# A change to a kernel

A Trainium2 kernel in raw Bass. Each change is traced through the code before it is run; then its result is given, and at the end why.

## The inputs

From the reference program:

~~~python
kernel_name = 'mk_flamingo_gated_d1_seqx_r8_055a3b'
~~~

The reference program's inputs, by name, type and shape:

~~~text
x: float32 [4, 256, 256]
ctx_2048: float32 [4, 256, 256]
g_xattn: float32 [1]
g_ffn: float32 [1]
L0_xattn_ln_w: float32 [256]
L0_xattn_ln_b: float32 [256]
L0_xattn_wq: float32 [2048, 256]
L0_xattn_wq_scale: float32 []
L0_xattn_q_in_scale: float32 [256]
L0_xattn_wqx: float32 [2048, 256]
L0_xattn_wqx_scale: float32 []
L0_xattn_qx_in_scale: float32 [256]
L0_xattn_wk: float32 [1024, 256]
L0_xattn_wk_scale: float32 []
L0_xattn_k_in_scale: float32 [256]
L0_xattn_wv: float32 [1024, 256]
L0_xattn_wv_scale: float32 []
L0_xattn_v_in_scale: float32 [256]
L0_xattn_w_kv_x: float32 [2048, 256]
L0_xattn_qln_w: float32 [128]
L0_xattn_qln_b: float32 [128]
L0_xattn_kln_w: float32 [128]
L0_xattn_kln_b: float32 [128]
L0_xattn_qxln_w: float32 [128]
L0_xattn_qxln_b: float32 [128]
L0_xattn_kxln_w: float32 [128]
L0_xattn_kxln_b: float32 [128]
L0_xattn_wproj: float32 [256, 4096]
L0_xattn_proj_w_scale: float32 []
L0_xattn_proj_in_scale: float32 []
L0_xattn_proj_smooth: float32 [4096]
L0_ffn_w_gate: float32 [256, 8]
L0_ffn_w1: float32 [8, 256, 512]
L0_ffn_w3: float32 [8, 256, 512]
L0_ffn_w2: float32 [8, 512, 256]
~~~

## The kernel

This version passes the check below. Parts that the changes do not touch are left out, as marked.

~~~python
from collections import namedtuple
from contextlib import ExitStack
import concourse.bass as bass
from concourse import mybir
P = 128
F32, F32R = mybir.dt.float32, mybir.dt.float32r
BF16, F16, I16 = mybir.dt.bfloat16, mybir.dt.float16, mybir.dt.int16
ALU = mybir.AluOpType
ACT = mybir.ActivationFunctionType
AX = mybir.AxisListType.X
EPS = 1e-5
FP8_MAX = 448.0
GRID = 2.0 ** -8
CLIP = FP8_MAX * GRID
ROUND7 = 1.5 * 2.0 ** 23 * 2.0 ** 7
ROWS = 1.5 * 2.0 ** 23 * P
C_LNW, C_LNB, C_INS, C_HLN, C_SMOOTH, C_SCAL = 0, 2, 4, 12, 20, 52
N_COLS = 60
S_WQ, S_WQX, S_WK, S_WV, S_PROJ, S_PIN, S_GX, S_GF = range(8)
# ... lines 20 to 28 stand in the diff
    KT = H // P
    ST = S // P
    D = P
    G = 8
    BLK = 8 * D
    NC_C = 6
    HC = 2 * S
    es = ExitStack()
    with es:
        def sb(name, shape, dt=F32):
            return es.enter_context(nc.sbuf_tensor(name, shape, dt))
        def sem(name):
# ... lines 41 to 46 stand in the diff
        stat6 = sb("stat6", [P, NT, 6])
        mv = sb("mv", [P, NT, 2])
        lnr = sb("lnr", [P, NT])
        ln_mr = sb("ln_mr", [P, NT])
        in_scale = sb("in_scale", [P, 8])
# ... lines 52 to 60 stand in the diff
        x1_mv = sb("x1_mv", [P, NT, 2])
        x1_rstd = sb("x1_rstd", [P, NT])
# ... lines 63 to 71 stand in the diff
        rstd = sb("rstd", [P, ST, 8])
        shared = sb("shared", [P, 2 * 2 * S + 3 * HC])
        qk = shared[:, 2 * 2 * S:]
        ctx_raw = shared[:, 0:KT * T].rearrange("p (k t) -> p k t", k=KT)
        qk_hi = sb("qk_hi", [P, 2, 3 * HC], F32R)
        qk_lo = sb("qk_lo", [P, 2, 3 * HC], F32R)
        v_hi = sb("v_hi", [P, B, ST, 2 * D], F32R)
        v_lo = sb("v_lo", [P, B, ST, 2 * D], F32R)
        nmax = sb("nmax", [P, 2, 2])
        psumm = sb("psumm", [P, 2, 2])
        rsum = sb("rsum", [P, 2, 2])
        probs = shared[:, 0:2 * 2 * S].rearrange("p (s t) -> p s t", s=2)
        pt_hi = sb("pt_hi", [P, ST * 2, S], F32R)
        pt_lo = sb("pt_lo", [P, ST * 2, S], F32R)
        y_bf = sb("y_bf", [P, 2, 2 * S], BF16)
        y16 = sb("y16", [P, 2, 2 * S], F16)
        cq = sb("cq", [P, 2, 2, 2 * S], F32R)
        gate = sb("gate", [P, 4])
        pj_a, pj_b = bank("pj_a"), bank("pj_b")
        s_bank = [bank("s_0"), bank("s_1")]
        t_bank = [bank("t_0"), route.bank]
        o_bank, acc_bank = bank("o_bank"), bank("acc_bank")
        cols_loaded = sem("cols_loaded")
        x_loaded = [sem(f"x_loaded_{c}") for c in range(3)]
# ... lines 96 to 106 left out
        pj_done, stats_ready, var_eps, rstd_ready, normq_done, normkv_done = (
            sem("pj_done"), sem("stats_ready"), sem("var_eps"), sem("rstd_ready"),
# ... lines 109 to 117 left out
        out_done, acc_read = sem("out_done"), sem("acc_read")
# ... lines 119 to 126 left out
        U = B * G
        pt_bank, hd_bank = t_bank
        E = route.gate_w.shape[2]
        T_LANE, T_BEFORE = firsts[0], firsts[-1]
        xnT = [start[:, b * KT * S:(b + 1) * KT * S].rearrange("p (k t) -> p k t", k=KT) for b in range(B)]
# ... lines 132 to 134 left out
        def input_tile(n):
            c = min(n // 8, 2)
            i, w = n - 8 * c, (chunks[c][1] - chunks[c][0]) * P
            typ, k = (i // KT, i % KT) if c < 2 else (i % 4, i // 4)
            if c < 2:
                return c, typ * KT + k, t_bank[c][:, k * w:(k + 1) * w], homes[c].bitcast(BF16)[:, i * w:(i + 1) * w]
            return c, typ * KT + k, t_bank[k][:], (y_bf, y16)[i % 2][:, i // 2 % 2, :].bitcast(BF16)
        def input_part(m):
            c = min(m // 4, 2)
            t = slice(chunks[c][0] * P, chunks[c][1] * P)
            if c < 2:
                h = homes[c][:, m % 4 * HC // 2:(m % 4 + 1) * HC // 2]
                return 2 * m + 2, h.bitcast(BF16), h.bitcast(F16), xq[:, m % 4, :, t]
            i = m - 8
            h = (y_bf, y16)[i % 2][:, i // 2 % 2, :]
            return 17 + i, h.bitcast(BF16), h.bitcast(F16), xq[:, i % 4, i // 4:i // 4 + 1, t]
        def above(value, least):
            return not isinstance(value, int) or value > least
        def below(unit):
            return not isinstance(unit, int) or unit < U
# ... lines 155 to 157 left out
        block = es.enter_context(nc.Block())
        def steps(step):
            for u in range(1, U):
                step(u // B, u // B % 2, u % B)
        @block.sync
        def _(sp):
# ... lines 164 to 166 left out
            def load_w(g):
                for blk, src, at, n in ((0, wq_v, g * 2 * D, 2), (2, wq_v, g * 2 * D + 2 * G * D, 2),
                                        (4, wq_v, g * D + 4 * G * D, 1), (7, wq_v, g * D + 5 * G * D, 1),
                                        (5, wkv_v, g * D, 1), (6, wkv_v, g * D + G * D, 1)):
                    sp.dma_start(w_raw[:, :, blk * D:(blk + n) * D],
                                 src[:, :, bass.ds(at, n * D)]).then_inc(w_loaded, 16)
            def load_wp(g):
                for a in range(2):
                    sp.dma_start(wp_raw[:, 2 * a:2 * a + 2, :],
                                 wp_v[:, bass.ds(g * 2 + a * 2 * G, 2), :]).then_inc(wp_loaded, 16)
            def load_x(c):
                t = slice(*chunks[c])
                sp.dma_start(acc[:, t], x.rearrange("b (s p) h -> p (b s) h", p=P)[:, t]).then_inc(x_loaded[c], 16)
            def load_ctx(c):
                t = slice(chunks[c][0] * P, chunks[c][1] * P)
                sp.dma_start(ctx_raw[:, :, t], ctxT.rearrange("(k p) t -> p k t", p=P)[:, :, t]).then_inc(ctx_loaded[c], 16)
            load_x(0)
            sp.dma_start(col[:], cols).then_inc(cols_loaded, 16)
            sp.dma_start(ident[:], eye).then_inc(cols_loaded, 16)
            load_x(1)
            load_w(0)
            load_ctx(0)
            load_ctx(1)
            load_x(2)
            load_ctx(2)
            load_wp(0)
            with sp.Fori(1, G) as g:
                sp.wait_ge(w_ready, g)
                sp.sem_inc(sync_gate, 1)
                load_w(g)
                sp.wait_ge(wp_ready, g)
                sp.sem_inc(sync_gate, 1)
                load_wp(g)
            sp.dma_start(route.gate_w[:], w_gate.rearrange("(k p) e -> p k e", p=P)).then_inc(route.gw_loaded, 16)
# ... lines 201 to 212 stand in the diff
                n = 2 * v + st if free is None else free
                t0 = (b * ST + st) * P
                if above(n, 0):
                    pe.wait_ge(normq_done, n)
                for typ, c0 in ((0, 0), (1, 2 * D)):
                    for i, (k, part) in enumerate(((0, 0), (0, 1), (1, 0), (1, 1))):
                        m = pe.matmul(to[:, c0:c0 + 2 * D], xq[:, typ, k, t0:t0 + P],
                                      w_ring[:, par, part, k, c0:c0 + 2 * D], start=i == 0, stop=i == 3)
                m.then_inc(pj_done, 1)
            def project_kv(v, par, b, st, to=pj_b, free=None):
                n = 2 * v + st if free is None else free
                t0 = (b * ST + st) * P
                if above(n, 0):
                    pe.wait_ge(normkv_done, n)
                for typ, c0, o0 in ((2, 4 * D, 0), (3, 7 * D, 3 * D)):
                    for i, (k, part) in enumerate(((0, 0), (0, 1), (1, 0), (1, 1))):
                        pe.matmul(to[:, o0:o0 + D], xq[:, typ, k, t0:t0 + P],
                                  w_ring[:, par, part, k, c0:c0 + D], start=i == 0, stop=i == 3)
                trio = [(k, c, part) for k in range(KT) for c, part in ((ctx_hi, 0), (ctx_hi, 1), (ctx_lo, 0))]
                for i, (k, c, part) in enumerate(trio):
                    m = pe.matmul(to[:, D:3 * D], c[:, k, t0:t0 + P], w_ring[:, par, part, k, 5 * D:7 * D],
                                  start=i == 0, stop=i == len(trio) - 1)
                m.then_inc(pj_done, 1)
            def scores(u, b, a, st):
# ... lines 237 to 245 left out
                for h in range(2):
                    qc = a * HC + h * S + st * P
                    for i, (l, r) in enumerate(((qk_hi, qk_hi), (qk_hi, qk_lo), (qk_lo, qk_hi))):
# ... lines 249 to 251 left out
            def turn_probs(u, a, st):
# ... lines 253 to 256 left out
                for kt in range(ST):
                    for h in range(2):
                        c = (kt * 2 + h) * P
                        m = pe.transpose(pt_bank[:, c:c + P], probs[:, st, h * S + kt * P:h * S + (kt + 1) * P], ident[:])
                m.then_inc(pt_done, 1)
            def turn_heads(u, b, i, to=hd_bank):
# ... lines 263 to 266 left out
                for j, blk in enumerate(((0, 1), (4, 5), (2, 3))[i]):
                    for st in range(ST):
                        c = (j * ST + st) * P
                        m = pe.transpose(to[:, c:c + P], qn[:, b % 2, st, blk * D:(blk + 1) * D], ident[:])
                m.then_inc(tq_done, 1)
            def values(u, b, a):
# ... lines 273 to 277 left out
                for i, (kt, l, r) in enumerate(trio):
# ... lines 279 to 282 left out
            def out_project(g, par, b, u, st):
# ... lines 284 to 290 left out
                for a in range(2):
                    for h in range(2):
                        for part in range(2):
                            m = pe.matmul(acc_bank[:, st * H:(st + 1) * H],
                                          cq[:, b % 2, a, h * S + st * P:h * S + (st + 1) * P],
                                          wp_ring[:, par, part, 2 * a + h, :], start=n == 0, stop=n == 7)
                            n += 1
                if st == ST - 1:
                    m.then_inc(out_done, 1)
            def turn_input(c):
# ... lines 301 to 303 left out
                for k in range(KT):
                    for j, t in enumerate(range(*chunks[c])):
                        to = t_bank[c][:, (k * 2 + j) * P:(k * 2 + j + 1) * P] if c < 2 else t_bank[k][:, j * P:(j + 1) * P]
                        m = pe.transpose(to, acc[:, t, k * P:(k + 1) * P], ident[:])
# ... lines 308 to 386 left out
            turn_probs(U - 1, 1, 0)
            out_project(G - 1, 1, B - 2, U - 2, 1)
            turn_probs(U - 1, 1, 1)
            values(U - 1, B - 1, 1)
            def turn_hat(b):
# ... lines 392 to 395 left out
                for k in range(KT):
                    for st in range(ST):
                        c = (k * ST + st) * P
                        m = pe.transpose(to[:, c:c + P], acc[:, b * ST + st, k * P:(k + 1) * P], ident[:])
                m.then_inc(xnt_turned, 1)
            def logits(b):
                pe.wait_ge(xnt_ready, b + 1)
                for st in range(ST):
                    t = b * ST + st
                    for k in range(KT):
                        m = pe.matmul(route.bank[:, t * E:(t + 1) * E], xnT[b][:, k, st * P:(st + 1) * P], route.gate_w[:, k, :],
                                      start=k == 0, stop=k == KT - 1)
# ... lines 408 to 416 left out
            for st in range(ST):
                out_project(G - 1, 1, B - 1, U - 1, st)
            turn_hat(2)
            pe.wait_ge(aff_done, 3 * U)
            pe.wait_ge(route.gw_loaded, 32)
# ... lines 422 to 425 left out
            pe.wait_ge(route.tables_cast, 3)
# ... lines 427 to 434 left out
            pe.matmul(route.bank[:, 2 * NT * E:(2 * NT + 1) * E], route.ones[:], route.bias[:],
                      start=False, stop=True).then_inc(route.ranked, 1)
        @block.scalar
        def _(act):
            def square_q(v, st, src=pj_a):
                act.wait_ge(pj_done, 2 * (2 * v + st) + 1)
# ... lines 441 to 443 left out
            def square_kv(v, b, st, src=pj_b):
                act.wait_ge(pj_done, 2 * (2 * v + st) + 2)
# ... lines 446 to 450 left out
                act.copy(v_hi[:, b, st, :], src[:, 2 * D:4 * D]).then_inc(stats_ready, 1)
# ... lines 452 to 460 left out
            def probs_hi(u, a, st):
                act.wait_ge(pt_done, 4 * u + 2 * a + st + 1)
                act.copy(pt_hi[:, :, st * P:(st + 1) * P],
                         pt_bank[:].rearrange("p (n s) -> p n s", n=4)).then_inc(pthi_done, 1)
            def affine(u, i, src=hd_bank):
                act.wait_ge(tq_done, 3 * u + i + 1)
                at = (0, 2 * HC, HC)[i]
                for w, c0, n in (((0, 0, HC),), ((2, 0, S), (3, S, S)), ((1, 0, HC),))[i]:
                    m = act.activation(qk[:, at + c0:at + c0 + n], src[:, c0:c0 + n], ACT.Identity,
                                       scale=head_w[:, 2 * w:2 * w + 1], bias=head_w[:, 2 * w + 1:2 * w + 2])
                m.then_inc(aff_done, 1)
            def smooth(g, u, a):
                n = 2 * u + a
                act.wait_ge(pv_done, n + 1)
                if not isinstance(n, int):
                    act.sem_inc(act_gate, 1)
                if above(n, 1):
                    act.wait_ge(clip_done, n - 1)
                    if not isinstance(n, int):
                        act.sem_inc(act_gate, 1)
                for h in range(2):
                    m = act.activation(y_bf[:, a, h * S:(h + 1) * S], o_bank[:, h * S:(h + 1) * S], ACT.Copy,
                                       scale=inv_smooth[:, bass.ds(g * 2 + a * 16 + h, 1)])
                m.then_inc(o_read, 1)
            def weights_hi(g, par, c):
# ... lines 486 to 489 left out
                if c == 0 and g > 1:
                    act.wait_ge(pj_done, 16 * (g - 1))
                k, c0 = c // 2, (c % 2) * BLK // 2
                act.copy(w_ring[:, par, 0, k, c0:c0 + BLK // 2], w_raw[:, k, c0:c0 + BLK // 2]).then_inc(w_hi_done, 1)
            act.wait_ge(cols_loaded, 32)
            act.activation(gate[:, 0:1], col[:, C_SCAL + S_GX:C_SCAL + S_GX + 1], ACT.Tanh).then_inc(gated, 1)
            act.activation(route.fgate[:], col[:, C_SCAL + S_GF:C_SCAL + S_GF + 1], ACT.Tanh).then_inc(route.f_gated, 1)
# ... lines 497 to 503 left out
            def split_ctx(c):
                act.wait_ge(ctx_loaded[c], 16)
                t = slice(chunks[c][0] * P, chunks[c][1] * P)
                act.copy(ctx_hi[:, :, t], ctx_raw[:, :, t]).then_inc(ctx_hi_done, 1)
# ... lines 508 to 529 left out
            for t in range(*chunks[2]):
                m = act.activation(acc[:, t, :], acc[:, t, :], ACT.Identity, scale=lnr[:, t:t + 1], bias=ln_mr[:, t:t + 1])
# ... lines 532 to 594 left out
            act.wait_ge(route.gw_loaded, 32)
            act.copy(route.before[:], route.table[:, T_BEFORE:T_BEFORE + P]).then_inc(route.tables_cast, 1)
            probs_hi(U - 1, 1, 0)
            probs_hi(U - 1, 1, 1)
            smooth(G - 1, U - 1, 1)
            def hat_copy(b):
                act.wait_ge(xnt_turned, b + 1)
                act.copy(xnT[b].rearrange("p k t -> p (k t)"), (pj_a, pj_b)[b % 2][:]).then_inc(xnt_ready, 1)
# ... lines 603 to 613 left out
        def _(dve):
# ... lines 615 to 659 left out
            def accumulate(u, b):
                dve.wait_ge(out_done, u + 1)
                a = acc[:, b * ST:(b + 1) * ST, :].rearrange("p s h -> p (s h)")
# ... lines 663 to 666 left out
            def x1_tiles(b):
# ... lines 668 to 670 left out
                dve.wait_ge(acc_read, U - B + b + 1)
                for t in tiles:
                    dve.scalar_tensor_tensor(x1[:, t, :], acc[:, t, :], attn_gate[:, 0:1], x1[:, t, :],
# ... lines 674 to 680 left out
            def x1_normalise(b):
                dve.wait_ge(x1_rstd_ready, b + 1)
                for t in range(b * ST, (b + 1) * ST):
                    dve.tensor_scalar(acc[:, t, :], x1[:, t, :], x1_mv[:, t, 0:1], x1_rstd[:, t:t + 1],
                                      ALU.subtract, ALU.mult).then_inc(row_norm, 1)
            def sum_weights(g, k):
# ... lines 687 to 689 left out
                dve.wait_ge(w_summed, KT * g + (1 - k if g == 0 else k) + 1)
                dve.tensor_scalar(w_mean[:, k], w_sum[:, k], -1.0 / D, None, ALU.mult).then_inc(w_meaned, 1)
            def centre_weights(g, k, blocks):
                dve.wait_ge(w_meaned, KT * g + (1 - k if g == 0 else k) + 1)
# ... lines 694 to 701 left out
            def weights_lo(g, par, c):
                dve.wait_ge(w_hi_done, 4 * g + ((c + 2) % 4 if g == 0 else c) + 1)
                k, c0 = c // 2, (c % 2) * BLK // 2
                m = dve.tensor_tensor(w_ring[:, par, 1, k, c0:c0 + BLK // 2], w_raw[:, k, c0:c0 + BLK // 2],
                                      w_ring[:, par, 0, k, c0:c0 + BLK // 2].bitcast(F32), ALU.subtract)
                if c == (1 if g == 0 else 3):
                    m.then_inc(w_ready, 1)
            def row_stats(c):
                tiles = range(*chunks[c])
                dve.wait_ge(x_loaded[c], 16)
                for t in tiles:
                    dve.bn_stats(stat6[:, t, :], acc[:, t, :]).then_inc(ln_chain, 1)
# ... lines 714 to 717 left out
            def row_normalise(c):
                dve.wait_ge(ln_rstd, c + 1)
                for t in range(*chunks[c]):
                    m = dve.tensor_scalar(acc[:, t, :], acc[:, t, :], mv[:, t, 0:1], lnr[:, t:t + 1], ALU.subtract, ALU.mult)
                m.then_inc(z_ready, 1)
            def clip_in(m):
                tiles, y, to, _ = input_part(m)
# ... lines 725 to 736 left out
            def ctx_rest(c):
                dve.wait_ge(ctx_hi_done, c + 1)
                t = slice(chunks[c][0] * P, chunks[c][1] * P)
                dve.tensor_tensor(ctx_lo[:, :, t], ctx_raw[:, :, t], ctx_hi[:, :, t].bitcast(F32),
                                  ALU.subtract).then_inc(ctx_split, 1)
            dve.memset(route.ones[:], 1.0).then_inc(route.tables_cast, 1)
            dve.memset(route.bias[:], (P - 1) / 2.0 / P).then_inc(route.tables_cast, 1)
# ... lines 744 to 754 left out
            for i in range(4):
                v = inv_in[:, i * KT:(i + 1) * KT]
                dve.scalar_tensor_tensor(in_scale[:, i * KT:(i + 1) * KT], v, GRID, col[:, C_LNW:C_LNW + KT], ALU.mult, ALU.mult)
                m = dve.scalar_tensor_tensor(in_shift[:, i * KT:(i + 1) * KT], v, GRID, col[:, C_LNB:C_LNB + KT],
# ... lines 759 to 763 left out
            for i, blks in enumerate(((0, 1), (2, 3), (4,), (7,))):
                for n in blks:
                    m = dve.tensor_tensor(w_scale[:, :, n], col[:, C_INS + i * KT:C_INS + (i + 1) * KT],
                                          col[:, C_SCAL + i:C_SCAL + i + 1].broadcast_to([P, KT]), ALU.mult)
# ... lines 768 to 807 left out
            for k in range(KT):
# ... lines 809 to 827 left out
            def step(g, par, b):
# ... lines 829 to 869 left out
                if above(u, 1):
                    accumulate(u - 2, (b - 2) % B)
                    if isinstance(u, int) and u - 2 >= U - B:
# ... lines 873 to 907 left out
            probs_lo(U - 1, 1, 0)
            quantise(U - 1, 0)
            accumulate(U - 2, B - 2)
            probs_lo(U - 1, 1, 1)
            x1_normalise(B - 3)
            x1_tiles(B - 2)
            quantise(U - 1, 1)
            x1_normalise(B - 2)
            accumulate(U - 1, B - 1)
            x1_tiles(B - 1)
            x1_normalise(B - 1)
            dve.wait_ge(route.gw_loaded, 32)
# ... lines 920 to 922 left out
            dve.tensor_tensor(route.gap[:, :, E:E + TOP], route.top[:, :, 0:TOP],
                              route.top[:, :, 0:1].broadcast_to([P, NT, TOP]), ALU.subtract).then_inc(route.gap_ready, 1)
        @block.gpsimd
        def _(pool):
            def wait(s, value):
                pool.wait_ge(s, value)
                if not isinstance(value, int):
                    pool.sem_inc(pool_gate, 1)
# ... lines 931 to 947 left out
            def widen(u, b, a):
                wait(grid_done, 2 * u + a + 1)
                if above(u, 1):
                    wait(out_done, u - 1)
# ... lines 952 to 959 left out
            def wp_hi(g, par, a):
                if a == 0:
                    wait(wp_loaded, 32 * (g + 1))
                    if above(g, 1):
                        wait(out_done, 4 * (g - 1))
                n = slice(2 * a, 2 * a + 2)
                pool.tensor_scalar(wp_ring[:, par, 0, n], wp_raw[:, n], 1.0, 1.0, ALU.mult, ALU.mult).then_inc(wp_hi_done, 1)
            def wp_lo(g, par, a):
                wait(wp_hi_done, 2 * g + a + 1)
                n = slice(2 * a, 2 * a + 2)
                m = pool.tensor_tensor(wp_ring[:, par, 1, n], wp_raw[:, n], wp_ring[:, par, 0, n].bitcast(F32),
# ... lines 971 to 993 left out
            def widen_in(m):
                _, _, y, to = input_part(m)
                pool.wait_ge(xq_grid, m + 1)
                pool.tensor_scalar(to, y.rearrange("p (k t) -> p k t", k=to.shape[1]), 1.0 / GRID, 1.0,
# ... lines 998 to 1031 left out
            def step(g, par, b):
# ... lines 1033 to 1042 left out
                        wp_hi(g + 1, 1 - par, b - 2)
                if isinstance(u, int) and u == U - 1:
                    x1_power(0)
                if below(u + 1):
                    heads_hi(u + 1, bh, 0)
                if above(u, 0):
                    scale_probs(u, 0, 0)
                if below(u + 2):
                    power(u + 2, 0)
                if above(u, 0):
                    scale_probs(u, 0, 1)
                if above(u, 0):
                    widen(u - 1, b1, 1)
                scale_probs(u, 1, 0)
                if below(u + 2):
                    power(u + 2, 1)
                if prep:
                    if b >= 2:
                        wp_lo(g + 1, 1 - par, b - 2)
            steps(step)
            scale_probs(U - 1, 1, 1)
            widen(U - 1, B - 1, 0)
            x1_power(B - 3)
            x1_power(B - 2)
# ... lines 1067 to 1076 stand in the diff
            return es.enter_context(nc.sbuf_tensor(name, shape, dt))
        def sem(name):
            return es.enter_context(nc.semaphore(name))
# ... lines 1080 to 1089 stand in the diff
        end_row = sb("end_row", [P, E])
        first_row = sb("first_row", [P, E])
        passed = sb("passed", [P, SLOTS, E])
        slot_f = sb("slot_f", [P, SLOTS])
        slot_expert = sb("slot_expert", [P, SLOTS], mybir.dt.int32)
        row = sb("row", [P, NT, E])
        row_pick = sb("row_pick", [P, TOP, NT, E])
        row_f = sb("row_f", [P, TOP, NT])
        prob = sb("prob", [P, NT, E + TOP])
        row_slot = sb("row_slot", [P, TOP * NT])
        row_place = sb("row_place", [P, TOP * NT])
        at_place = sb("at_place", [P, TOP * NT, P], BF16)
        at_slot = sb("at_slot", [P, TOP * NT, SLOTS], BF16)
        id_slot = sb("id_slot", [P, 2, TOP * NT, SLOTS], BF16)
        slot_token = sb("slot_token", [P, SLOTS], mybir.dt.uint32)
        factor = sb("factor", [P, TOP, NT])
        left = sb("left", [P, 2, TOP * NT])
        factor_part = sb("factor_part", [P, 3, TOP * NT], BF16)
        off_place = sb("off_place", [P, TOP * NT])
        scale_slot = sb("scale_slot", [P, 3, TOP * NT, SLOTS], BF16)
        row_scale = sb("row_scale", [P, SLOTS])
        silu_first = sb("silu_first", [P, 1])
        chosen = route.chosen
        last_start = sb("last_start", [P, E])
        late = sb("late", [P, E])
        in_last = sb("in_last", [P, E], BF16)
        over = sb("over", [P, E])
        fill_place = sb("fill_place", [P, E])
        fill_off = sb("fill_off", [P, E])
        fill_at_slot = sb("fill_at_slot", [P, E, SLOTS], BF16)
        fill_id = sb("fill_id", [P, 2, E, SLOTS], BF16)
        fill_at_place = sb("fill_at_place", [P, E, P], BF16)
        row_out = sb("row_out", [P, SLOTS])
        wrap = sb("wrap", [P, SLOTS])
        slot_out = sb("slot_out", [P, SLOTS], mybir.dt.uint32)
        xs = sb("xs", [P, 2, H])
        xsT_hi = sb("xsT_hi", [P, 2, KT, P], F32R)
        xsT_lo = sb("xsT_lo", [P, 2, KT, P], F32R)
        act_h = sb("act_h", [P, 2, I])
        hid = sb("hid", [P, 2, I])
        hidT = sb("hidT", [P, 2, I])
        y_sb = sb("y_sb", [P, 2, H])
        h1_bank = [bank("h1_0"), bank("h1_1")]
# ... lines 1133 to 1139 stand in the diff
        placed, tokens_found, tokens_known = sem("placed"), sem("tokens_found"), sem("tokens_known")
        xt_done, xt_ready, xt_split = sem("xt_done"), sem("xt_ready"), sem("xt_split")
        w_high, w_split = sem("w_high"), sem("w_split")
        h_done, silu_done, hid_ready, ht_done, ht_ready, y_done, y_copied = (
            sem("h_done"), sem("silu_done"), sem("hid_ready"), sem("ht_done"), sem("ht_ready"), sem("y_done"), sem("y_copied"))
        scattered = sem("scattered")
# ... lines 1146 to 1152 stand in the diff
        def steps(eng, step):
            for n in range(3):
                step(n, n % 2)
            with eng.Fori(0, (SLOTS - 7) // 2) as pair:
                step(2 * pair + 3, 1)
                step(2 * pair + 4, 0)
            for n in range(SLOTS - 4, SLOTS):
                step(n, n % 2)
        def least(value, n):
            return not isinstance(value, int) or value >= n
        def loads(n, par):
# ... lines 1164 to 1178 stand in the diff
            def turn_rows(n, par):
                pe.wait_ge(slot_loaded[par], loads(n, par))
                if least(n, 1):
                    pe.wait_ge(xt_split, n)
                for k in range(KT):
                    m = pe.transpose(xt_bank[:, k * P:(k + 1) * P], xs[:, par, k * P:(k + 1) * P], ident[:])
                m.then_inc(xt_done, 1)
            def hidden(n, par, i):
                if i == 0:
                    pe.wait_ge(xt_split, n + 1)
                    if least(n, 2):
                        pe.wait_ge(hid_ready, n - 1)
                bk = (h1_bank, h3_bank)[i]
                pe.wait_ge(w_split, 2 * n + i + 1)
                trio = [(k, l, r) for k in range(KT) for l, r in ((xsT_hi, w13_hi), (xsT_hi, w13_lo), (xsT_lo, w13_hi))]
                for j, (k, l, r) in enumerate(trio):
                    m = pe.matmul(bk[par][:], l[:, par, k, :], r[:, par, i, k * I:(k + 1) * I],
                                  start=j == 0, stop=j == len(trio) - 1)
                m.then_inc(h_done, 1)
            def turn_hidden(n, par):
                pe.wait_ge(hid_ready, n + 1)
                if least(n, 1):
                    pe.wait_ge(ht_ready, n)
                for j in range(IT):
                    m = pe.transpose(ht_bank[:, j * P:(j + 1) * P], hid[:, par, j * P:(j + 1) * P], ident[:])
                m.then_inc(ht_done, 1)
            def down(n, par):
                e = pe.value_load(slot_expert[0:1, bass.ds(n, 1)], min_val=0, max_val=E - 1)
# ... lines 1207 to 1209 left out
                for j in range(IT):
                    m = pe.matmul(y_bank[par][:, 0:H], hidT[:, par, j * P:(j + 1) * P],
                                  w2_sb[:, bass.ds(e, 1), j, :].rearrange("p e i -> p (e i)"), start=j == 0, stop=j == IT - 1)
# ... lines 1213 to 1246 left out
                    pe.wait_ge(scales_known, 1)
                    pe.wait_ge(tokens_known, 1)
                if not isinstance(n, int) or n + 2 < SLOTS:
                    turn_rows(n + 2, par)
                more = not isinstance(n, int) or n + 1 < SLOTS
                if more:
                    hidden(n + 1, 1 - par, 0)
                if least(n, 1):
                    down(n - 1, 1 - par)
                if more:
                    hidden(n + 1, 1 - par, 1)
                turn_hidden(n, par)
            steps(pe, step)
            down(SLOTS - 1, 0)
        @block.scalar
        def _(act):
            act.wait_ge(route.gap_ready, 1)
            act.activation(prob[:], gap[:], ACT.Exp, scale=CAP).then_inc(exped, 1)
            act.activation(silu_first[:], table[:, 0:1], ACT.Silu)
            def rows_turned(n, par):
                act.wait_ge(xt_done, n + 1)
                if least(n, 2):
                    act.wait_ge(h_done, 2 * (n - 2) + 2)
# ... lines 1270 to 1282 stand in the diff
            rows_turned(1, 1)
            def step(n, par):
                act.wait_ge(h_done, 2 * n + 1)
                if least(n, 2):
                    act.wait_ge(hid_ready, n - 1)
                act.activation(act_h[:, par, :], h1_bank[par][:], ACT.Silu).then_inc(silu_done, 1)
                if not isinstance(n, int) or n + 2 < SLOTS:
                    rows_turned(n + 2, par)
                    weights_high(n + 2, par)
                act.wait_ge(ht_done, n + 1)
                if least(n, 2):
                    act.wait_ge(y_done, n - 1)
                act.copy(hidT[:, par, :], ht_bank[:]).then_inc(ht_ready, 1)
            steps(act, step)
        @block.vector
        def _(dve):
            chain = [0]
            def link(m):
                chain[0] += 1
                m.then_inc(routed, 1)
                dve.wait_ge(routed, chain[0])
            def over_e(v, n=NT):
                return v.rearrange("p (t o) -> p t o", o=1).broadcast_to([P, n, E])
            def over_rows(v, n=NT):
# ... lines 1307 to 1309 left out
            dve.wait_ge(ranked, 1)
# ... lines 1311 to 1319 left out
            rows = row_f[:].rearrange("p j t -> p (j t)")
            link(dve.tensor_scalar(row_slot[:], rows, ROWS, ROWS, ALU.add, ALU.subtract))
            dve.tensor_tensor(at_slot[:], table[:, T_SLOT:T_SLOT + SLOTS].rearrange("p (o s) -> p o s", o=1)
                              .broadcast_to([P, TOP * NT, SLOTS]), over_slots(row_slot[:]), ALU.is_equal).then_inc(sloted, 1)
            link(dve.tensor_tensor(row_place[:], rows, row_slot[:], ALU.subtract))
# ... lines 1325 to 1339 left out
            dve.wait_ge(exped, 1)
            dve.wait_ge(route.f_gated, 1)
            link(dve.tensor_reduce(total[:], prob[:, :, 0:E], AX, ALU.add))
            link(dve.reciprocal(total[:], total[:]))
            link(dve.tensor_scalar(total[:], total[:], route.fgate[:, 0:1], None, ALU.mult))
            link(dve.tensor_tensor(factor[:], prob[:, :, E:E + TOP].rearrange("p t j -> p j t"),
                                   total[:].rearrange("p (o t) -> p o t", o=1).broadcast_to([P, TOP, NT]), ALU.mult))
            whole = factor[:].rearrange("p j t -> p (j t)")
            link(dve.tensor_copy(factor_part[:, 0, :], whole))
            link(dve.tensor_tensor(left[:, 0, :], whole, factor_part[:, 0, :], ALU.subtract))
            link(dve.tensor_copy(factor_part[:, 1, :], left[:, 0, :]))
            link(dve.tensor_tensor(left[:, 1, :], left[:, 0, :], factor_part[:, 1, :], ALU.subtract))
            link(dve.tensor_copy(factor_part[:, 2, :], left[:, 1, :]))
            for part in range(3):
                m = dve.tensor_tensor(scale_slot[:, part], at_slot[:], over_slots(factor_part[:, part, :]), ALU.mult)
            m.then_inc(weighed, 1)
            def rows_rest(n, par):
                dve.wait_ge(xt_ready, n + 1)
                if least(n, 2):
                    dve.wait_ge(h_done, 2 * (n - 2) + 2)
                dve.tensor_tensor(xsT_lo[:, par].rearrange("p k c -> p (k c)"), xt_bank[:, 0:KT * P],
                                  xsT_hi[:, par].rearrange("p k c -> p (k c)"), ALU.subtract).then_inc(xt_split, 1)
            def expert_of(n):
                return dve.value_load(slot_expert[0:1, bass.ds(n, 1)], min_val=0, max_val=E - 1)
            def weights_rest(n, par, e, i):
# ... lines 1365 to 1371 stand in the diff
                link(dve.tensor_scalar(last_start[:], end_row[:], -float(P), None, ALU.add))
                dve.tensor_tensor(over[:], y_bank[0][:, 2 * NT * E:2 * NT * E + E], rows_of[:], ALU.subtract)
                dve.tensor_tensor(fill_at_slot[:], table[:, T_SLOT:T_SLOT + SLOTS].rearrange("p (o s) -> p o s", o=1).broadcast_to([P, E, SLOTS]),
                                  last_start[:].rearrange("p (e o) -> p e o", o=1).broadcast_to([P, E, SLOTS]), ALU.is_equal)
                link(dve.scalar_tensor_tensor(late[:], last_start[:], -(P - 1) / 2.0, tokens[1], ALU.add, ALU.is_le))
                dve.tensor_tensor(in_last[:], late[:], tokens[0], ALU.mult).then_inc(last_known, 1)
            def fill_places():
                dve.wait_ge(last_known, 1)
                dve.wait_ge(last_ranked, 1)
                link(dve.scalar_tensor_tensor(fill_place[:], y_bank[1][:, SLOTS:SLOTS + E], -1.0, over[:], ALU.mult, ALU.add))
                link(dve.scalar_tensor_tensor(fill_place[:], in_last[:], float(NT * P), fill_place[:], ALU.mult, ALU.add))
                link(dve.tensor_scalar(fill_place[:], fill_place[:], table[:, T_ROW:T_ROW + 1], (P + 1) / 2.0, ALU.add, ALU.add))
                link(dve.tensor_scalar(fill_off[:], fill_place[:], -1.0, table[:, T_ROW:T_ROW + 1], ALU.mult, ALU.add))
                for part, v in enumerate((table[:, T_TILE:T_TILE + E], fill_off[:])):
                    dve.tensor_tensor(fill_id[:, part], fill_at_slot[:], v.rearrange("p (e o) -> p e o", o=1).broadcast_to([P, E, SLOTS]),
                                      ALU.mult)
            def fill_table():
                for e in range(0, E, QUARTER):
                    m = dve.tensor_tensor(fill_at_place[:, e:e + QUARTER, :],
                                          table[:, T_PLACE:T_PLACE + P].rearrange("p (o r) -> p o r", o=1).broadcast_to([P, QUARTER, P]),
                                          fill_place[:, e:e + QUARTER].rearrange("p (e o) -> p e o", o=1).broadcast_to([P, QUARTER, P]),
                                          ALU.is_equal)
                m.then_inc(fill_known, 1)
            def out_rows_known():
# ... lines 1396 to 1399 left out
            def take_y(n, par):
# ... lines 1401 to 1403 left out
                dve.tensor_scalar(y_sb[:, par, :], y_bank[par][:, 0:H], row_scale[:, bass.ds(n, 1)], None,
# ... lines 1405 to 1439 left out
        def _(pool):
# ... lines 1441 to 1446 left out
            pool.wait_ge(route.hat_stored, 32)
            pool.wait_ge(tokens_known, 1)
            def load(n, par):
                if n >= 2:
                    pool.wait_ge(xt_done, n - 1)
                pool.indirect_dma_start(xs[:, par, :], None, x_hat,
                                        bass.IndirectOffsetOnAxis(ap=slot_token[:, n:n + 1], axis=0)).then_inc(slot_loaded[par], 16)
            out_rows = out.rearrange("b s h -> (b s) h")
            def scatter(n, par):
# ... lines 1456 to 1458 left out
                pool.indirect_dma_start(out_rows, bass.IndirectOffsetOnAxis(ap=slot_out[:, n:n + 1], axis=0),
# ... lines 1460 to 1462 left out
            pool.wait_ge(route.sums_begun, 16)
# ... lines 1464 to 1468 left out
                    scatter(n - 1, (n - 1) % 2)
            scatter(SLOTS - 1, (SLOTS - 1) % 2)
def slot_count(tokens, experts):
    return (2 * tokens + experts * (P - 1)) // P
def block_kernel(nc, x, ctxT, wT, wkvT, wpT, cols, eye, w_gate, w1, w3, w2, tables, out):
    B, S, H = x.shape
    slots = slot_count(B * S, w1.shape[0])
    x_hat = nc.dram_tensor("x_hat", [B * S + P, H], F32).ap()
    T, E = B * S // P, w1.shape[0]
    firsts = table_columns(E, slots, TOP * T)
    es = ExitStack()
    with es:
        def sb(name, shape, dt=F32):
            return es.enter_context(nc.sbuf_tensor(name, shape, dt))
        acc = sb("acc", [P, T, H])
        attn_gate = sb("attn_gate", [P, 1])
        ident = sb("ident", [P, P])
        col = sb("col", [P, N_COLS])
        half = sb("half", [P, 8])
        spare = sb("spare", [P, T * H])
        row_norm = es.enter_context(nc.semaphore("row_norm"))
        route = Route(
            no_row=sb("no_row", [P, 1, H]), gate_w=sb("gate_w", [P, H // P, E]), table=sb("table", [P, tables.shape[1]]), ones=sb("ones", [P, P], BF16),
            before=sb("before", [P, P], BF16), bias=sb("bias", [P, E], BF16), cap=sb("cap", [P, T, E]), top=sb("top", [P, T, 8]),
# ... lines 1493 to 1503 stand in the diff
        firsts.append(at)
        at += width
    return firsts
def tables(np, tokens, experts):
    middle = np.arange(P) - (P - 1) / 2.0
    earlier = np.tril(np.ones((experts, experts), np.float32), -1)
    flat = [np.arange(experts), earlier.ravel(), np.arange(slot_count(tokens, experts)) * P,
            np.tile(np.arange(0, tokens, P), 2) - tokens, middle]
    same = np.tile(np.concatenate(flat).astype(np.float32), (P, 1))
    return np.concatenate([same, middle.astype(np.float32)[:, None], np.triu(np.ones((P, P), np.float32), 1)], axis=1)
def kernel(**inputs):
    import numpy as np
    import concourse.bacc as bacc
    from concourse.bass_utils import run_bass_kernel_spmd
    i = {k: np.asarray(v) for k, v in inputs.items()}
    a = {k.removeprefix("L0_xattn_"): v for k, v in i.items()}
    def per_tile(v):
        return v.reshape(-1, P).T
    def spread(v):
        return np.broadcast_to(v.reshape(1, 1), (P, 1))
    cols = np.concatenate(
        [per_tile(a[n]) for n in ("ln_w", "ln_b", "q_in_scale", "qx_in_scale", "k_in_scale", "v_in_scale",
                                  "qln_w", "qln_b", "qxln_w", "qxln_b", "kln_w", "kln_b", "kxln_w", "kxln_b",
                                  "proj_smooth")]
        + [spread(a[n]) for n in ("wq_scale", "wqx_scale", "wk_scale", "wv_scale", "proj_w_scale", "proj_in_scale",
                                  "g_xattn", "g_ffn")], axis=1)
    arrays = {
        "x": i["x"],
        "ctxT": i["ctx_2048"].reshape(-1, i["x"].shape[-1]).T,
        "wT": np.concatenate([a[n].T for n in ("wq", "wqx", "wk", "wv")], axis=1),
        "wkvT": a["w_kv_x"].T,
        "wpT": a["wproj"].T,
# ... lines 1536 to 1538 left out
        "w1": i["L0_ffn_w1"],
        "w3": i["L0_ffn_w3"],
        "w2": i["L0_ffn_w2"],
        "tables": tables(np, i["x"].shape[0] * i["x"].shape[1], i["L0_ffn_w1"].shape[0]),
# ... lines 1543 to 1545 left out
    args = [nc.dram_tensor(k, v.shape, mybir.dt.from_np(v.dtype), kind="ExternalInput").ap() for k, v in arrays.items()]
    out = nc.dram_tensor("out", i["x"].shape, F32, kind="ExternalOutput").ap()
# ... lines 1548 to 1550 left out
~~~

## The check

Each version is built for the chip and then run in the instruction-level simulator with its race detector on. The run must end, and the outputs must be finite and agree with the reference within bounds. A version can fail by a data race, a semaphore race, a deadlock, NaN or inf, wrong values, a read of memory that it has not written, or a refusal by the build. The simulator fills memory that was never written with NaN and refuses most reads of bytes that still belong to an earlier tile.

## Change 1, to the kernel above

~~~diff
--- before.py
+++ after.py
@@ -20,9 +20,9 @@
 CAP = 30.0
 TOP = 2
 Route = namedtuple("Route", "gate_w table ones before bias cap top top_i top_f pick chosen gap fgate bank "
-                            "no_row row_cleared gw_loaded hat_stored sums_begun tables_cast f_gated gap_ready ranked")
+                            "no_row row_cleared e_loaded gw_loaded hat_stored sums_begun tables_cast f_gated gap_ready ranked")
 def attention(nc, x, ctxT, wT, wkvT, wpT, cols, eye, w_gate, tables, firsts, acc, attn_gate, ident, col, half, spare, row_norm,
-              route, x_hat, out):
+              route, x_hat, out, expert_w, w1, w3, w2):
     B, S, H = x.shape
     T = B * S
     NT = T // P
@@ -41,6 +41,12 @@
             return es.enter_context(nc.semaphore(name))
         def bank(name):
             return es.enter_context(nc.psum_tensor(name, [P, 512], F32))
+        w_ring = sb("w_ring", [P, 2, 2, KT, BLK], F32R)
+        xq = sb("xq", [P, 4, KT, T], F32R)
+        ctx_hi = sb("ctx_hi", [P, KT, T], F32R)
+        ctx_lo = sb("ctx_lo", [P, KT, T], F32R)
+        wp_raw = sb("wp_raw", [P, 4, H])
+        wp_ring = sb("wp_ring", [P, 2, 2, 4, H], F32R)
         inv_in = sb("inv_in", [P, 8])
         inv_smooth = sb("inv_smooth", [P, 32])
         head_w = sb("head_w", [P, 8])
@@ -52,9 +58,6 @@
         in_shift = sb("in_shift", [P, 8])
         QN = 2 * ST * NC_C * D
         start = sb("start", [P, QN + NC_C * D // 2])
-        xq = sb("xq", [P, 4, KT, T], F32R)
-        ctx_hi = sb("ctx_hi", [P, KT, T], F32R)
-        ctx_lo = sb("ctx_lo", [P, KT, T], F32R)
         w_raw = spare[:].rearrange("p (k c) -> p k c", k=KT)
         x1 = spare[:].rearrange("p (t h) -> p t h", t=NT)
         x1_stat6 = sb("x1_stat6", [P, NT, 6])
@@ -63,9 +66,6 @@
         w_sum = sb("w_sum", [P, KT, NC_C])
         w_scale = sb("w_scale", [P, KT, 8])
         w_mean = sb("w_mean", [P, KT, NC_C])
-        w_ring = sb("w_ring", [P, 2, 2, KT, BLK], F32R)
-        wp_raw = sb("wp_raw", [P, 4, H])
-        wp_ring = sb("wp_ring", [P, 2, 2, 4, H], F32R)
         qn = start[:, 0:QN].rearrange("p (u s c) -> p u s c", u=2, s=ST)
         sq_junk = start[:, QN:].bitcast(BF16).rearrange("p (n d) -> p n d", d=D)
         ssq = sb("ssq", [P, ST, 8])
@@ -201,12 +201,24 @@
             sp.dma_start(route.table[:], tables).then_inc(route.gw_loaded, 16)
             sp.wait_ge(w_ready, G)
             sp.dma_start(x1, x.rearrange("b (s p) h -> p (b s) h", p=P)).then_inc(x_reloaded, 16)
+            def load_expert(e):
+                n = KT * w1.shape[2]
+                at = expert_w[:, 3 * e * n:3 * (e + 1) * n]
+                for i, w in enumerate((w1, w3, w2)):
+                    rows = w.shape[1] // P
+                    sp.dma_start(at[:, i * n:(i + 1) * n].rearrange("p (k c) -> p k c", k=rows),
+                                 w[e].rearrange("(k p) c -> p k c", p=P)).then_inc(route.e_loaded, 16)
+            sp.wait_ge(pj_done, 4 * U)
+            for e in range(E - 1):
+                load_expert(e)
             sp.wait_ge(row_norm, NT)
             hat_rows = x_hat.rearrange("(t p) h -> p t h", p=P)
             sp.dma_start(hat_rows[:, 0:NT], acc[:]).then_inc(route.hat_stored, 16)
             sp.wait_ge(route.row_cleared, 1)
             sp.dma_start(hat_rows[:, NT:NT + 1], route.no_row[:]).then_inc(route.hat_stored, 16)
             sp.dma_start(out.rearrange("b (s p) h -> p (b s) h", p=P), x1).then_inc(route.sums_begun, 16)
+            sp.wait_ge(out_done, U)
+            load_expert(E - 1)
         @block.tensor
         def _(pe):
             def project_q(v, par, b, st, to=pj_a, free=None):
@@ -1067,10 +1079,12 @@
             widen(U - 1, B - 1, 1)
             x1_power(B - 1)
             pool.memset(route.no_row[:], 0.0).then_inc(route.row_cleared, 1)
-def experts(nc, w1, w3, w2, firsts, out, acc, ident, route, x_hat, SLOTS):
+def experts(nc, expert_w, firsts, out, acc, ident, route, x_hat, SLOTS, inner):
     NT, H = acc.shape[1:]
-    E, _, I = w1.shape
-    KT, IT = H // P, I // P
+    E = route.gate_w.shape[2]
+    KT = H // P
+    I = inner
+    IT = I // P
     es = ExitStack()
     with es:
         def sb(name, shape, dt=F32):
@@ -1080,10 +1094,12 @@
         def bank(name):
             return es.enter_context(nc.psum_tensor(name, [P, 512], F32))
         table, top, pick, gap = route.table, route.top, route.pick, route.gap
-        w13_sb = sb("w13_sb", [P, E, 2, KT, I])
+        by_expert = expert_w[:, 0:E * 3 * KT * I].rearrange("p (e n) -> p e n", e=E)
+        w13_sb = by_expert[:, :, 0:2 * KT * I].rearrange("p e (i n) -> p e i n", i=2)
+        w2_sb = by_expert[:, :, 2 * KT * I:3 * KT * I].rearrange("p e (j h) -> p e j h", j=IT)
         w13_hi = sb("w13_hi", [P, 2, 2, KT * I], F32R)
         w13_lo = sb("w13_lo", [P, 2, 2, KT * I], F32R)
-        w2_sb = sb("w2_sb", [P, E, IT, H])
+        sb("expert_home", expert_w.shape)
         total = sb("total", [P, NT])
         rows_of = sb("rows_of", [P, E])
         pairs = sb("pairs", [P, E, E])
@@ -1133,7 +1149,7 @@
         h3_bank = [bank("h3_0"), bank("h3_1")]
         ht_bank, xt_bank = bank("ht_bank"), bank("xt_bank")
         y_bank = [route.bank, bank("y_1")]
-        e_loaded, routed, exped, ranked = sem("e_loaded"), sem("routed"), sem("exped"), route.ranked
+        routed, exped, ranked = sem("routed"), sem("exped"), route.ranked
         sloted, pool_placed = sem("sloted"), sem("pool_placed")
         slots_known = sem("slots_known")
         slot_loaded = [sem("slot_loaded_0"), sem("slot_loaded_1")]
@@ -1146,7 +1162,6 @@
         last_known, last_ranked, fill_known, fill_found, out_known = (
             sem("last_known"), sem("last_ranked"), sem("fill_known"), sem("fill_found"), sem("out_known"))
         weighed, scales_found, scales_known = sem("weighed"), sem("scales_found"), sem("scales_known")
-        expert_gate = sem("expert_gate")
         T_LANE, T_BEFORE8, T_SLOT, T_TILE, T_PLACE, T_ROW, T_BEFORE = firsts
         block = es.enter_context(nc.Block())
         QUARTER = TOP * NT // 4
@@ -1164,15 +1179,6 @@
             return 8 * (n - par) + 16
         @block.sync
         def _(sp):
-            with sp.Fori(0, E) as e:
-                sp.dma_start(w13_sb[:, bass.ds(e, 1), 0].rearrange("p e k i -> p (e k) i"),
-                             w1[bass.ds(e, 1)].rearrange("e (k p) i -> p (e k) i", p=P)).then_inc(e_loaded, 16)
-                sp.dma_start(w13_sb[:, bass.ds(e, 1), 1].rearrange("p e k i -> p (e k) i"),
-                             w3[bass.ds(e, 1)].rearrange("e (k p) i -> p (e k) i", p=P)).then_inc(e_loaded, 16)
-                sp.dma_start(w2_sb[:, bass.ds(e, 1)].rearrange("p e k i -> p (e k) i"),
-                             w2[bass.ds(e, 1)].rearrange("e (k p) i -> p (e k) i", p=P)).then_inc(e_loaded, 16)
-                sp.wait_ge(e_loaded, 48 * (e + 1))
-                sp.sem_inc(expert_gate, 1)
             sp.wait_ge(scattered, 16 * SLOTS)
         @block.tensor
         def _(pe):
@@ -1270,13 +1276,13 @@
                 act.copy(xsT_hi[:, par].rearrange("p k c -> p (k c)"), xt_bank[:, 0:KT * P]).then_inc(xt_ready, 1)
             def weights_high(n, par):
                 e = act.value_load(slot_expert[0:1, bass.ds(n, 1)], min_val=0, max_val=E - 1)
-                act.wait_ge(e_loaded, 48 * (e + 1))
                 for i in range(2):
                     if least(n, 2):
                         act.wait_ge(h_done, 2 * (n - 2) + i + 1)
                         act.wait_ge(w_split, 2 * (n - 2) + i + 1)
-                    act.copy(w13_hi[:, par, i, :], w13_sb[:, bass.ds(e, 1), i].rearrange("p e k i -> p (e k i)")).then_inc(w_high, 1)
+                    act.copy(w13_hi[:, par, i, :], w13_sb[:, bass.ds(e, 1), i].rearrange("p e n -> p (e n)")).then_inc(w_high, 1)
             act.wait_ge(slots_known, 1)
+            act.wait_ge(route.e_loaded, 48 * E)
             weights_high(0, 0)
             rows_turned(0, 0)
             weights_high(1, 1)
@@ -1365,7 +1371,7 @@
                 dve.wait_ge(w_high, 2 * n + i + 1)
                 if least(n, 2):
                     dve.wait_ge(h_done, 2 * (n - 2) + i + 1)
-                dve.tensor_tensor(w13_lo[:, par, i, :], w13_sb[:, bass.ds(e, 1), i].rearrange("p e k i -> p (e k i)"),
+                dve.tensor_tensor(w13_lo[:, par, i, :], w13_sb[:, bass.ds(e, 1), i].rearrange("p e n -> p (e n)"),
                                   w13_hi[:, par, i, :], ALU.subtract).then_inc(w_split, 1)
             def last_rows():
                 tokens = [v[:].rearrange("p t e -> p (t e)")[:, 0:E * E:E + 1] for v in (chosen, row)]
@@ -1493,11 +1499,14 @@
             top_i=sb("top_i", [P, T, 8], mybir.dt.uint32), top_f=sb("top_f", [P, T, TOP]), pick=sb("pick", [P, TOP, T, E]),
             chosen=sb("chosen", [P, T, E], BF16), gap=sb("gap", [P, T, E + TOP]), fgate=sb("fgate", [P, 1]),
             bank=es.enter_context(nc.psum_tensor("route_bank", [P, 512], F32)),
-            **{n: es.enter_context(nc.semaphore(n)) for n in ("row_cleared", "gw_loaded", "hat_stored", "sums_begun", "tables_cast", "f_gated",
+            **{n: es.enter_context(nc.semaphore(n)) for n in ("row_cleared", "e_loaded", "gw_loaded", "hat_stored", "sums_begun", "tables_cast", "f_gated",
                                                               "gap_ready", "ranked")})
+        home = [P, E * 3 * (H // P) * w1.shape[2]]
+        with nc.sbuf_tensor("expert_w", home, F32) as expert_w:
+            pass
         attention(nc, x, ctxT, wT, wkvT, wpT, cols, eye, w_gate, tables, firsts, acc, attn_gate, ident, col, half, spare, row_norm,
-                  route, x_hat, out)
-        experts(nc, w1, w3, w2, firsts, out, acc, ident, route, x_hat, slots)
+                  route, x_hat, out, expert_w, w1, w3, w2)
+        experts(nc, expert_w, firsts, out, acc, ident, route, x_hat, slots, w1.shape[2])
 def table_columns(experts, slots, rows):
     at, firsts = 0, []
     for width in (experts, experts * experts, slots, rows, P, 1, P):
~~~

### Trace

1. The diff in order.
 - `Route` gains `e_loaded`; `attention` gains `expert_w, w1, w3, w2`.
 - `w_ring, xq, ctx_hi, ctx_lo, wp_raw, wp_ring` become attention's first SBUF allocations and leave their old places.
 - SP in attention gets `load_expert`: experts 0..E-2 after `pj_done >= 4*U`, the last after `out_done >= U`.
 - `experts` takes `expert_w` and `inner`. `w13_sb` and `w2_sb` become views of `expert_w`. `w13_hi` and `w13_lo` are still allocated, then `sb("expert_home", ...)` in w2_sb's old place.
 - The local `e_loaded`, `expert_gate` and the SP Fori load loop go.
 - ACT waits `route.e_loaded >= 48 * E` once instead of per slot. ACT and DVE views are renamed.
 - `block_kernel` allocates `expert_w` in a `with` whose body is `pass`, so its space is free again at once.

2. Sizes. Four K-by-part pairs and `c < 2` typ indexing give KT=2, H=256. `pt_bank` is viewed as n=4 blocks of ST*2, so ST=2 and S=256. `wp_hi(g + 1, 1 - par, b - 2)` for a in 0..1 gives B=4, so T=1024, NT=8, U=32. `act.copy(hidT[:, par, :], ht_bank[:])` gives I=512, IT=4. One expert takes 3*1024*4 = 12288 bytes per partition. Top-8 tensors and the SBUF size point to E=8 (E=16 alone would need 196608 bytes beside everything else). SLOTS = (2048+1016)//128 = 23, odd as `steps` needs. `expert_w` is 98304 bytes.

3. Addresses in attention. Let A be the first free byte after block_kernel's tensors. `expert_w` starts at A. Scoped allocation then gives w_ring A+0..32768, xq ..65536, ctx_hi ..73728, ctx_lo ..81920, wp_raw ..86016, wp_ring ..102400. The 98304 bytes lie inside this run, so the early loads touch no other attention tensor.

4. Experts 0..6 fill A+0..86016, which includes all of wp_raw. Does `pj_done >= 128` cover its last readers? Each unit adds 4 to pj_done, so 128 means every projection has finished reading w_ring, xq and ctx. The last `wp_lo(7, .., 1)` is issued in Pool step u=27. `project_q(31, ..)` waits `normq_done >= 62`, which needs unit 30's normalisation. Its `power(30, ..)` is issued in Pool step 28, behind that wp_lo, and each Q7 core works in order. The printed lines support the order, though the normalisation body is left out. Finding: closed for the printed part.

5. Expert 7 fills A+86016..98304 inside wp_ring. Its load is behind `sp.wait_ge(out_done, U)`. All output projections have then read wp_ring. Closed.

6. Counts: 3 DMAs times 16 times 8 experts is 384 = 48*E. The single wait takes the full total, so sharing the semaphore among DMAs in flight does no harm. DVE reads weights after `w_high`, PE reads w2 after a chain through w_split, both behind ACT's wait. The removed `expert_gate` had only its increment in the Fori. SP's added waits depend on nothing that SP issues after them. No deadlock appears.

7. View shapes. `at[:, i*n:(i+1)*n]` for w1 is (k c) with k=2, c=512; w2 has rows=4, c=256; both total 1024 per partition. `by_expert` slices 0:2048 for w13 and 2048:3072 for w2. `"p e n -> p (e n)"` on one expert gives 1024 elements. All agree.

8. Who owns A in `experts`? Attention's stack has unwound, so allocation resumes at A. The first three calls are:
 `w13_hi = sb("w13_hi", [P, 2, 2, KT * I], F32R)`: 16384 bytes, A+0..16384.
 `w13_lo = sb("w13_lo", ...)`: A+16384..32768.
 `sb("expert_home", expert_w.shape)`: A+32768..131072.
 The placeholder is meant to keep A..A+98304 clear, but it stands after two working buffers. The weights are at A, not at A+32768. So w13_hi and w13_lo lie over experts 0, 1 and most of 2. `w_ring` in attention stood first; the placeholder here does not.

9. Run it. Slot 0 belongs to expert 0 for any ordinary routing. `weights_high(0, 0)` copies A+0..4096 onto itself, then A+4096..8192 onto itself, as rounded F32R. DVE's `w13_lo = w13_sb - w13_hi` then gives zero low parts, written at A+16384.., over expert 1. `weights_high(1, 1)` writes par 1, A+8192..16384. That is expert 0's w2 (A+8192..12288) and expert 1's first w1 half. `down(0, 0)` has not yet run, so it multiplies by w1/w3 data. The result is wrong on every schedule.

10. Is any of these overlaps also unordered? Take PE `down(0, 0)`, reading `w2_sb[e=0]` at A+8192..12288, and ACT `weights_high(3, 1)`, writing A+8192..16384. PE step 1 issues turn_rows(3), hidden(2, 0, 0), down(0), hidden(2, 0, 1). ACT step 1 waits `h_done >= 3`, runs Silu, then `rows_turned(3)` waits `xt_done >= 4` and `h_done >= 4`; weights_high(3) waits `h_done >= 3`, `w_split >= 3`, then 4 and 4. xt_done 4 comes from turn_rows(3), before down(0). h_done 4 comes from hidden(1, ., 1) in PE step 0. w_split 4 comes from DVE's work for slot 1. ACT's y_done wait starts at n=2, after this write. Nothing makes ACT wait for down(0), so read and write race on the same bytes.

11. The middle trips repeat this: par-1 copies keep rewriting expert 0's w2 while down may read it, and DVE writes w13_lo over experts 1 and 2 while ACT reads those experts for later slots. Slots of experts 3..7 read clean bytes above A+36864.

12. Weighing. The loads in attention hold up. The fault is the place of `sb("expert_home", ...)`: after w13_hi and w13_lo, so these alias live weights. Finite wrong values are certain, and an unordered PE read against ACT write exists at slots 0 and 3. The detector meets the race during the run, before outputs are compared. The forecast is a data race, with wrong values as the second candidate.

Verdict before the run: it fails with a data race (chance of passing: 5 in 100).

### Result

The version read memory that it had not written, or went out of bounds.

~~~text
RuntimeError: Attempt to read data for sbuf tensor expert_w (id: 26) accessed memory that's potentially conflicting with
  - w13_hi (line 1091, 
~~~

## Trying a fix

Step 8 found this: `expert_home` comes after `w13_hi`, so the 16384 bytes of `w13_hi` start where `expert_w` starts. The message names that pair: `expert_w` (id 26) is the read, `w13_hi` with line 1091 the conflicting tensor; the text after that is cut.

~~~diff
--- before.py
+++ after.py
@@ -1098,7 +1098,7 @@
         w13_sb = by_expert[:, :, 0:2 * KT * I].rearrange("p e (i n) -> p e i n", i=2)
         w2_sb = by_expert[:, :, 2 * KT * I:3 * KT * I].rearrange("p e (j h) -> p e j h", j=IT)
+        sb("expert_home", expert_w.shape)
         w13_hi = sb("w13_hi", [P, 2, 2, KT * I], F32R)
         w13_lo = sb("w13_lo", [P, 2, 2, KT * I], F32R)
-        sb("expert_home", expert_w.shape)
         total = sb("total", [P, NT])
         rows_of = sb("rows_of", [P, E])
~~~

The placeholder now takes A+0..98304, exactly the range of `expert_w`, and `w13_hi` starts at A+98304. The space total stays the same. `expert_home` is never written, so the bytes should still count as those of `expert_w`. The risk is a memory check that goes by allocation alone. It is not likely enough to outweigh the restored layout. Chance of passing: 88 in 100.

The patched version passed the check.

The patched version passed, which confirms that the placeholder's place caused the refused read; it was not run on a chip. The patch cures the overlap: both working buffers now lie beyond the weights. It adds no wait, keeps the whole change and gives up no overlap of loads with attention. The forecast's fear of a check "that goes by allocation alone" did not come true. The trace of the order of the last `wp_raw` read rests in part on left-out lines.

## Why change 1 failed

The message shows the rule at work: bytes that `w13_hi` has taken may not be read through the older handle `expert_w`. The statement of the check names such a refusal only for bytes of an earlier tile; here the conflicting tensor is the later one. Allocation alone does not decide it, since in the patched version `expert_home` covers the same bytes, unused in the printed code. Before the change, `w13_sb` and `w2_sb` were live allocations of their own. By the code a chip would be harmed too (not run): the splits write over live expert weights.

The trace in hindsight. Step 8 found the cause. Step 12 went wrong in ranking it: "The detector meets the race during the run, before outputs are compared". It weighed a race only against wrong values, and never against the check's own rule that most reads of bytes belonging to another tile are refused. That rule applies at an early read through `expert_w`, likely in DVE's split of slot 0, whereas the race in step 10 needs `weights_high(3, 1)` and `down(0, 0)`. Where slot 0 belongs to expert 0, as step 9 takes it, this read comes before `weights_high(3, 1)`, which waits for `w_split` of slot 1.

Step 9 assumed that the copies onto themselves would run and went on to arithmetic. The run was refused at a read and never reached a result, so it bears out neither "The result is wrong on every schedule" nor step 12's "Finite wrong values are certain". Its "for any ordinary routing" is likewise unproved, and the place of the refusal hangs on it, since the two buffers overlap only experts 0, 1 and part of 2.

Step 9 also misnames a range: A+12288..16384 is the whole of expert 1's w1 (1024 elements of 4 bytes), not its "first w1 half", and what lands on expert 0's w2 at A+8192..12288 is the w1 high part alone.

The race of step 10 rests on the same overlap, so the patched version does not have it.

To carry over. Where a tensor's handle outlives its allocation, check that no tensor which the later scope writes lies on its bytes while they are still to be read. A placeholder does this only if it covers those very bytes, which here means that it must be the first allocation of the scope. Also, where a read that waits for the write over its bytes comes ahead of the racing accesses, as here, rank its refusal ahead of a race or wrong values from the same overlap.
